# A change to a kernel

A Trainium2 kernel in raw Bass. Each change is traced through the code before it is run; then its result is given, and at the end why.

## The reference

~~~python
import numpy as np
import jax
import jax.numpy as jnp
def _softmax(x, axis=-1):
    return jax.nn.softmax(x, axis=axis)
def _gelu(x):
    return jax.nn.gelu(x, approximate=True)
def _silu(x):
    return jax.nn.silu(x)
def _sigmoid(x):
    return jax.nn.sigmoid(x)
def _layernorm(x, axis=-1, eps=1e-05):
    m = jnp.mean(x, axis=axis, keepdims=True)
    v = jnp.var(x, axis=axis, keepdims=True)
    return (x - m) / jnp.sqrt(v + eps)
def _scatter_add(tgt, idx, src, axis=0):
    return tgt.at[idx].add(src)
def _segment_sum(src, seg, n):
    return jax.ops.segment_sum(src, seg, n)
kernel_name = 'mk_cond_resid_d1_seqx_r2_a8e0ed'
def setup_inputs(seed: int=0):
    np.random.seed(seed)
    _w = jnp.asarray
    def _rec_inputs():
        import jax
        import jax.numpy as jnp
        _rk = jax.random.key(seed)
        x = -0.0001546 + 1 * jax.random.normal(jax.random.fold_in(_rk, 1), (8, 512, 512), jnp.float32)
        _lenS = 512 - jax.random.randint(jax.random.fold_in(_rk, 7), (8,), 0, max(1, 512 // 4) + 1, jnp.int32)
        _lenS2 = 512 - jax.random.randint(jax.random.fold_in(_rk, 8), (8,), 0, max(1, 512 // 4) + 1, jnp.int32)
        itok_B_1_98 = jax.random.randint(jax.random.fold_in(_rk, 11), (8,), 1, 99, jnp.int32)
        return (x, itok_B_1_98)
    x, itok_B_1_98 = _rec_inputs()
    def _L0_cond_setup():
        import jax, jax.numpy as jnp
        import numpy as np
        B = 128
        D = 512
        K = 100
        key = jax.random.key(seed)
        kx, kt, ks = jax.random.split(key, 3)
        x = jax.random.normal(kx, (B, D, D), dtype=jnp.float32)
        T = jax.random.normal(kt, (K, D, D), dtype=jnp.float32)
        fwd_steps = jax.random.randint(ks, (B,), 1, K + 1, dtype=jnp.int64)
        return {'x': x, 'fwd_steps': fwd_steps, 'T': T}
    _L0_cond_all = _L0_cond_setup()
    _L0_cond_in = {k: v for k, v in _L0_cond_all.items() if k in ('T',)}
    del _L0_cond_all
    return {'x': x, 'itok_B_1_98': itok_B_1_98, 'L0_cond_T': _L0_cond_in['T']}
def reference(x, itok_B_1_98, L0_cond_T):
    import jax
    import jax.numpy as jnp
    def _L0_cond_ref(x, fwd_steps, T):
        import jax, jax.numpy as jnp
        import numpy as np
        B = 128
        D = 512
        K = 100
        Tb = T[fwd_steps - 1]
        return jnp.einsum('bij,bjk->bik', Tb, x)
    x = x + _L0_cond_ref(x, itok_B_1_98, L0_cond_T)
    return x
_drawn_inputs = setup_inputs
def setup_inputs(seed=0):
    import zlib
    import numpy as np
    out = dict(_drawn_inputs(seed))
    spreads = {}
    factors = {}
    for name, (base, spread) in spreads.items():
        noise = np.random.default_rng([zlib.crc32(name.encode()), seed]).standard_normal(out[name].shape)
        drawn = base * np.exp(spread * noise) if base else spread * noise
        out[name] = jnp.asarray(drawn.astype(out[name].dtype))
    for name, factor in factors.items():
        out[name] = (out[name] * factor).astype(out[name].dtype)
    return out
~~~

## The kernel

This version passes the check below.

~~~python
import concourse.bass as bass
from concourse import mybir
from contextlib import ExitStack
def cond_resid(nc, x, itok, T, out):
    fp32 = mybir.dt.float32
    fp32r = mybir.dt.float32r
    ALU = mybir.AluOpType
    COPY = mybir.ActivationFunctionType.Copy
    B, D, _ = x.shape
    K = T.shape[0]
    P = 128
    N = D // P
    Q = 32
    G = P // Q
    UNITS = B * N
    PAIRS = UNITS // 2
    X_SLOTS, T_SLOTS, X_SETS, T_SETS, OUT_SLOTS = 4, 3, 3, 4, 2
    RADIX = 4096.0
    LEAN = 1.0 - 0.5 / RADIX
    BY_PE = [N, N - 1] + [1] * (B - 2)
    FIRST_X = [(0, 1), (1, 2), (2, 4)]
    WARM, REWARM = 4, 4
    HALVES = [slice(0, D // 2), slice(D // 2, D)]
    x_part = x.rearrange("b (p u) k -> b p u k", u=N)
    out_part = out.rearrange("b (p u) k -> b p u k", u=N)
    T_rows = T.rearrange("t (p n) j -> t p n j", n=N)
    T_part = T.rearrange("t (m q n) (g c) -> t n g q m c", n=N, q=Q, g=G)
    itok_row = itok.rearrange("(a b) -> a b", a=1)
    ctx = ExitStack()
    with ctx:
        sb = lambda name, shape, dt: ctx.enter_context(nc.sbuf_tensor(name, shape, dt))
        ps = lambda name, shape: ctx.enter_context(nc.psum_tensor(name, shape, fp32))
        sem = lambda name: ctx.enter_context(nc.semaphore(name))
        x_sb = [sb(f"x_sb{s}", [P, N, D], fp32) for s in range(X_SLOTS)]
        T_sb = [sb(f"T_sb{s}", [P, N, D], fp32) for s in range(T_SLOTS)]
        xH = [sb(f"xH{s}", [P, N, D], fp32r) for s in range(X_SETS)]
        xL = [sb(f"xL{s}", [P, N, D], fp32r) for s in range(X_SETS)]
        xD = [sb(f"xD{s}", [P, N, D], fp32r) for s in range(X_SETS)]
        TH_r = [sb(f"TH_r{s}", [P, 2, N, P], fp32r) for s in range(T_SETS)]
        TL = [sb(f"TL{s}", [P, 2, N, P], fp32r) for s in range(T_SETS)]
        TD_r = [sb(f"TD_r{s}", [P, 2, N, P], fp32r) for s in range(T_SETS)]
        out_sb = [sb(f"out_sb{s}", [P, N, D], fp32) for s in range(OUT_SLOTS)]
        eye = sb("eye", [P, P], fp32)
        itok_sb = sb("itok_sb", [1, B], itok.dtype)
        turned = ps("turned", [P, 2, N, P])
        xH_copy = ps("xH_copy", [P, 2, D])
        same = [ps(f"same{i}", [P, D]) for i in range(2)]
        diff = [ps(f"diff{i}", [P, D]) for i in range(2)]
        last_diff = [diff[(UNITS - 1) % 2], same[UNITS % 2]]
        eye_step = sem("eye_step")
        itok_loaded = sem("itok_loaded")
        x_loaded = [sem(f"x_loaded{s}") for s in range(X_SLOTS)]
        first_x_loaded = [sem(f"first_x_loaded{i}") for i in range(len(FIRST_X))]
        T_loaded = [[sem(f"T_loaded{s}_{n}") for n in range(N)] for s in range(T_SLOTS)]
        turned_by_pe = sem("turned_by_pe")
        turned_by_dve = sem("turned_by_dve")
        TH_ready = sem("TH_ready")
        TL_ready = sem("TL_ready")
        TD_ready = sem("TD_ready")
        xH_ready = sem("xH_ready")
        xH_copied = sem("xH_copied")
        first_xL_ready = sem("first_xL_ready")
        xL_ready = sem("xL_ready")
        xD_ready = sem("xD_ready")
        same_ready = sem("same_ready")
        seeded = sem("seeded")
        diff_ready = sem("diff_ready")
        last_diff_ready = sem("last_diff_ready")
        sum_ready = sem("sum_ready")
        stored = [sem(f"stored{s}") for s in range(OUT_SLOTS)]
        last_stored = sem("last_stored")
        block = ctx.enter_context(nc.Block())
        def single_units(k):
            return [2, 3] if k == 0 else []
        def T_pairs(k):
            return [p for p in {0: [], 1: [2, 3]}.get(k, [k + 2]) if p < PAIRS]
        def x_halves(k):
            return [h for h in [k + 2] if h < 2 * B]
        def xD_halves(k):
            return [h for h in [k + 1] if 2 <= h < 2 * B]
        def by_pe(U):
            return U % N < BY_PE[U // N]
        def turns_by_pe(U):
            return sum(by_pe(V) for V in range(U))
        def turns_by_dve(U):
            return U - turns_by_pe(U)
        def wait_turned(eng, U):
            eng.wait_ge(turned_by_pe, turns_by_pe(U))
            if turns_by_dve(U):
                eng.wait_ge(turned_by_dve, turns_by_dve(U))
        def T_transfers(b):
            if b == 0:
                return {0: (1, 1), 1: (2, 1), 2: (N, 1)}
            pe = BY_PE[b]
            return {n: (min(n + 2, pe), 1) for n in range(0, pe, 2)} | {n: (n + 1, G) for n in range(pe, N)}
        def wait_T_loaded(eng, U):
            b, n = U // N, U % N
            s = b % T_SLOTS
            first = max(f for f in T_transfers(b) if f <= n)
            count = sum(T_transfers(c)[first][1] for c in range(s, b + 1, T_SLOTS) if first in T_transfers(c))
            eng.wait_ge(T_loaded[s][first], 16 * count)
        def half(tiles, h):
            return tiles[h // 2 % X_SETS][:, 2 * (h % 2):2 * (h % 2) + 2]
        def load_x(eng, b, tiles=slice(0, N)):
            eng.dma_start(x_sb[b % X_SLOTS][:, tiles], x_part[b, :, tiles]).then_inc(x_loaded[b % X_SLOTS], 16)
        def load_T(eng, t, b):
            s = b % T_SLOTS
            for n, (end, pieces) in T_transfers(b).items():
                if pieces == 1:
                    eng.dma_start(T_sb[s][:, n:end], T_rows[bass.ds(t, 1), :, n:end].rearrange("a p n j -> (a p) n j")
                                  ).then_inc(T_loaded[s][n], 16)
                    continue
                for g in range(G):
                    eng.dma_start(T_sb[s][g * Q:(g + 1) * Q, n].rearrange("q (m c) -> q m c", m=G),
                                  T_part[bass.ds(t, 1), n, g].rearrange("a q m c -> (a q) m c")
                                  ).then_inc(T_loaded[s][n], 16)
        def store(eng, b, tiles, done, cols=slice(0, D)):
            eng.dma_start(out_part[b, :, tiles, cols], out_sb[b % OUT_SLOTS][:, tiles, cols]).then_inc(done, 16)
        @block.sync
        def _(sp):
            def matrix(entry):
                t = sp.value_load(entry) - 1
                t = t + (t < 0) * K
                t = t * (t > 0)
                t = t + (t > K - 1) * (K - 1 - t)
                return sp.snap(t, min_val=0, max_val=K - 1)
            t = matrix(itok_row[0:1, 0:1])
            load_T(sp, t, 0)
            load_x(sp, 1)
            sp.wait_ge(itok_loaded, 16)
            for b in range(1, T_SLOTS):
                load_T(sp, matrix(itok_sb[0:1, b:b + 1]), b)
            for b in range(B - 1):
                if b + T_SLOTS < B:
                    t = matrix(itok_sb[0:1, b + T_SLOTS:b + T_SLOTS + 1])
                    wait_turned(sp, (b + 1) * N)
                    load_T(sp, t, b + T_SLOTS)
                for n in (2, N):
                    sp.wait_ge(sum_ready, b * N + n)
                    store(sp, b, slice(n - 2, n), stored[b % OUT_SLOTS])
            sp.wait_ge(sum_ready, UNITS - 1)
            store(sp, B - 1, slice(N - 2, N - 1), last_stored)
            sp.wait_ge(sum_ready, UNITS + 1)
            store(sp, B - 1, slice(N - 1, N), last_stored, HALVES[1])
            sp.wait_ge(last_stored, 16 * 4)
            for s in range(OUT_SLOTS):
                sp.wait_ge(stored[s], 32 * ((B - 2 - s) // OUT_SLOTS + 1))
        @block.scalar
        def _(act):
            def cut_first_x(u):
                act.wait_ge(first_x_loaded[min(u, 2)], 16)
                nc.scalar.activation(xH[0][:, u], x_sb[0][:, u], COPY, scale=LEAN).then_inc(xH_ready, 1)
            def cut_x_half(h):
                b = h // 2
                act.wait_ge(x_loaded[b % X_SLOTS], 16 * ((b - 1) // X_SLOTS + 1))
                if b >= X_SETS:
                    act.wait_ge(same_ready, (b - X_SETS + 1) * N)
                i = 2 * (h % 2)
                nc.scalar.activation(half(xH, h), x_sb[b % X_SLOTS][:, i:i + 2], COPY, scale=LEAN).then_inc(xH_ready, 2)
            def copy_xH_half(h):
                act.wait_ge(xH_ready, 2 * h + 2)
                if h:
                    act.wait_ge(xD_ready, 2 * h)
                nc.scalar.activation(xH_copy[:], half(xH, h).bitcast(fp32), COPY).then_inc(xH_copied, 2)
            def cut_T(U):
                wait_turned(act, U + 1)
                if U >= 2:
                    act.wait_ge(TL_ready, U - 1)
                nc.scalar.activation(TH_r[U // 2][:, U % 2], turned[:, U % 2], COPY, scale=LEAN / RADIX).then_inc(TH_ready, 1)
            def cut_T_pair(p):
                wait_turned(act, 2 * p + 2)
                if p >= T_SETS:
                    act.wait_ge(same_ready, 2 * (p - T_SETS) + 2)
                    act.wait_ge(TD_ready, 2 * (p - T_SETS) + 2)
                nc.scalar.activation(TH_r[p % T_SETS][:], turned[:], COPY, scale=LEAN / RADIX).then_inc(TH_ready, 2)
            def seed(U):
                act.wait_ge(same_ready, U + 1)
                if U >= 2:
                    act.wait_ge(sum_ready, U - 1)
                if U < UNITS - 1:
                    nc.scalar.activation(diff[U % 2][:], same[U % 2][:], COPY, scale=-(RADIX + 1.0)).then_inc(seeded, 1)
                    return
                act.wait_ge(seeded, U)
                for bank, cols in zip(last_diff, HALVES):
                    nc.scalar.activation(bank[:, cols], same[U % 2][:, cols], COPY, scale=-(RADIX + 1.0)).then_inc(seeded, 1)
            for done, (u, end) in zip(first_x_loaded, FIRST_X):
                act.dma_start(x_sb[0][:, u:end], x_part[0, :, u:end]).then_inc(done, 16)
            act.dma_start(itok_sb[:], itok_row).then_inc(itok_loaded, 16)
            for u in range(N):
                cut_first_x(u)
            cut_T(0)
            copy_xH_half(0)
            cut_T(1)
            copy_xH_half(1)
            for k in range(PAIRS):
                b = k // 2
                seed(2 * k)
                for U in single_units(k)[:1]:
                    cut_T(U)
                x_first = k % 2 or k == 2
                if x_first:
                    for h in x_halves(k):
                        cut_x_half(h)
                for p in T_pairs(k)[:1]:
                    cut_T_pair(p)
                if not x_first:
                    for h in x_halves(k):
                        cut_x_half(h)
                if k % 2 == 0 and k and b + 2 < B:
                    if b >= 2:
                        act.wait_ge(sum_ready, (b - 1) * N)
                    load_x(act, b + 2)
                seed(2 * k + 1)
                for U in single_units(k)[1:]:
                    cut_T(U)
                for h in x_halves(k):
                    copy_xH_half(h)
                for p in T_pairs(k)[1:]:
                    cut_T_pair(p)
                if k == 0:
                    load_x(act, 2)
            act.wait_ge(sum_ready, (B - 1) * N + 2)
            store(act, B - 1, slice(0, 2), last_stored)
            act.wait_ge(sum_ready, UNITS)
            store(act, B - 1, slice(N - 1, N), last_stored, HALVES[0])
        @block.gpsimd
        def _(pool):
            nc.gpsimd.memset(eye[:], 0.0).then_inc(eye_step, 1)
            pool.wait_ge(eye_step, 1)
            nc.gpsimd.affine_select(out=eye[:], in_=eye[:], compare_op=ALU.not_equal, fill=1.0,
                                    base=0, pattern=[[-1, P]], channel_multiplier=1).then_inc(eye_step, 1)
            def cut_x_half(h):
                b, i = h // 2, 2 * (h % 2)
                pool.wait_ge(xH_ready, 2 * h + 2)
                nc.gpsimd.tensor_tensor(half(xL, h), x_sb[b % X_SLOTS][:, i:i + 2], half(xH, h).bitcast(fp32),
                                        ALU.subtract).then_inc(xL_ready, 2)
            def cut_T(U):
                pool.wait_ge(TL_ready, U + 1)
                nc.gpsimd.tensor_tensor(TD_r[U // 2][:, U % 2], TH_r[U // 2][:, U % 2].bitcast(fp32),
                                        TL[U // 2][:, U % 2].bitcast(fp32), ALU.subtract).then_inc(TD_ready, 1)
            def cut_T_pair(p):
                s = p % T_SETS
                pool.wait_ge(TL_ready, 2 * p + 2)
                if p >= T_SETS:
                    pool.wait_ge(diff_ready, 2 * (p - T_SETS) + 2)
                nc.gpsimd.tensor_tensor(TD_r[s][:], TH_r[s][:].bitcast(fp32), TL[s][:].bitcast(fp32), ALU.subtract
                                        ).then_inc(TD_ready, 2)
            cut_T(0)
            cut_T(1)
            for k in range(PAIRS):
                for U in single_units(k)[:1]:
                    cut_T(U)
                for h in x_halves(k):
                    cut_x_half(h)
                for U in single_units(k)[1:]:
                    cut_T(U)
                for p in T_pairs(k):
                    cut_T_pair(p)
        @block.vector
        def _(dve):
            def first_xL(u):
                dve.wait_ge(xH_ready, u + 1)
                nc.vector.tensor_tensor(xL[0][:, u], x_sb[0][:, u], xH[0][:, u].bitcast(fp32), ALU.subtract
                                        ).then_inc(first_xL_ready, 1)
            def cut_x_half(h):
                if h < 2:
                    dve.wait_ge(first_xL_ready, 2 * h + 2)
                else:
                    dve.wait_ge(xL_ready, 2 * h - N + 2)
                dve.wait_ge(xH_copied, 2 * h + 2)
                if h // 2 >= X_SETS:
                    dve.wait_ge(diff_ready, (h // 2 - X_SETS + 1) * N)
                nc.vector.scalar_tensor_tensor(half(xD, h), half(xL, h).bitcast(fp32), -RADIX, xH_copy[:],
                                               ALU.mult, ALU.add).then_inc(xD_ready, 2)
            def turn(U):
                b, n = U // N, U % N
                wait_T_loaded(dve, U)
                dve.wait_ge(TL_ready, U - 1)
                nc.vector.transpose(turned[:, U % 2].rearrange("p u (m q) -> p m u q", q=Q),
                                    T_sb[b % T_SLOTS][:, n].rearrange("p (m c u) -> p m u c", c=Q, u=N)
                                    ).then_inc(turned_by_dve, 1)
            def turn_pair(p):
                for U in (2 * p, 2 * p + 1):
                    if not by_pe(U):
                        turn(U)
            def cut_T(U):
                dve.wait_ge(TH_ready, U + 1)
                nc.vector.scalar_tensor_tensor(TL[U // 2][:, U % 2], TH_r[U // 2][:, U % 2].bitcast(fp32), -RADIX,
                                               turned[:, U % 2], ALU.mult, ALU.add).then_inc(TL_ready, 1)
            def cut_T_pair(p):
                s = p % T_SETS
                dve.wait_ge(TH_ready, 2 * p + 2)
                nc.vector.scalar_tensor_tensor(TL[s][:], TH_r[s][:].bitcast(fp32), -RADIX, turned[:],
                                               ALU.mult, ALU.add).then_inc(TL_ready, 2)
            def sum_up(U):
                b, n = U // N, U % N
                dve.wait_ge(diff_ready, U + 1)
                if n == 0 and b >= OUT_SLOTS:
                    dve.wait_ge(stored[b % OUT_SLOTS], 32 * (b // OUT_SLOTS))
                nc.vector.tensor_tensor(out_sb[b % OUT_SLOTS][:, n], x_sb[b % X_SLOTS][:, n], diff[U % 2][:],
                                        ALU.subtract).then_inc(sum_ready, 1)
            for u in range(N):
                first_xL(u)
            cut_T(0)
            cut_x_half(0)
            cut_T(1)
            cut_x_half(1)
            for k in range(PAIRS):
                for p in T_pairs(k)[:1]:
                    turn_pair(p)
                for h in xD_halves(k):
                    cut_x_half(h)
                if k:
                    sum_up(2 * k - 1)
                for U in single_units(k):
                    cut_T(U)
                for p in T_pairs(k)[:1]:
                    cut_T_pair(p)
                for p in T_pairs(k)[1:]:
                    turn_pair(p)
                sum_up(2 * k)
                for p in T_pairs(k)[1:]:
                    cut_T_pair(p)
            for i, cols in enumerate(HALVES):
                dve.wait_ge(last_diff_ready, i + 1)
                nc.vector.tensor_tensor(out_sb[(B - 1) % OUT_SLOTS][:, N - 1, cols], x_sb[(B - 1) % X_SLOTS][:, N - 1, cols],
                                        last_diff[i][:, cols], ALU.subtract).then_inc(sum_ready, 1)
        @block.tensor
        def _(pe):
            def warm_up():
                for i in range(2):
                    for j in range(N):
                        nc.tensor.matmul(diff[i][:, j * P:(j + 1) * P], eye[:], eye[:], start=(j == 0), stop=(j == N - 1))
                rewarm(WARM)
            def rewarm(times):
                for _ in range(times):
                    nc.tensor.matmul(same[1][:, 0:P], eye[:], eye[:], start=True, stop=True)
            def turn(U):
                s, n = U // N % T_SLOTS, U % N
                wait_T_loaded(pe, U)
                if U >= 2:
                    pe.wait_ge(TL_ready, U - 1)
                rows = T_sb[s][:, n].rearrange("p (c j) -> p j c", j=N)
                for j in range(N):
                    done = nc.tensor.transpose(turned[:, U % 2, j], rows[:, j], eye[:])
                done.then_inc(turned_by_pe, 1)
            def turn_pair(p):
                for U in (2 * p, 2 * p + 1):
                    if by_pe(U):
                        turn(U)
            def multiply_high(U):
                b, n = U // N, U % N
                p, i, s = U // 2 % T_SETS, U % 2, b % X_SETS
                if U >= 2:
                    pe.wait_ge(seeded, U - 1)
                pe.wait_ge(TH_ready, U + 1)
                for j in range(N):
                    if n == 0:
                        pe.wait_ge(xH_ready, b * N + j + 1)
                    nc.tensor.matmul(same[U % 2][:], TH_r[p][:, i, j], xH[s][:, j], start=(j == 0), stop=False)
            def multiply_low(U):
                b, n = U // N, U % N
                p, i, s = U // 2 % T_SETS, U % 2, b % X_SETS
                pe.wait_ge(TL_ready, U + 1)
                for j in range(N):
                    if n == 0 and b == 0:
                        pe.wait_ge(first_xL_ready, j + 1)
                    elif n == 0:
                        pe.wait_ge(xL_ready, (b - 1) * N + j + 1)
                    done = nc.tensor.matmul(same[U % 2][:], TL[p][:, i, j], xL[s][:, j], start=False, stop=(j == N - 1))
                done.then_inc(same_ready, 1)
            def multiply_diff(U):
                b, n = U // N, U % N
                p, i, s = U // 2 % T_SETS, U % 2, b % X_SETS
                pe.wait_ge(seeded, U + 1)
                pe.wait_ge(TD_ready, U + 1)
                for j in range(N):
                    if n == 0:
                        pe.wait_ge(xD_ready, b * N + j + 1)
                    done = nc.tensor.matmul(diff[U % 2][:], TD_r[p][:, i, j], xD[s][:, j], start=False,
                                            stop=(j == N - 1), skip_group_check=True)
                done.then_inc(diff_ready, 1)
            def multiply_last_diff(U):
                p, i, s = U // 2 % T_SETS, U % 2, U // N % X_SETS
                pe.wait_ge(seeded, U + 2)
                pe.wait_ge(TD_ready, U + 1)
                for bank, cols in zip(last_diff, HALVES):
                    for j in range(N):
                        done = nc.tensor.matmul(bank[:, cols], TD_r[p][:, i, j], xD[s][:, j, cols], start=False,
                                                stop=(j == N - 1), skip_group_check=True)
                    done.then_inc(last_diff_ready, 1)
            pe.wait_ge(eye_step, 2)
            warm_up()
            turn(0)
            rewarm(REWARM)
            for k in range(PAIRS):
                multiply_high(2 * k)
                if k == 0:
                    turn(1)
                multiply_low(2 * k)
                for U in single_units(k)[:1]:
                    turn(U)
                for p in T_pairs(k)[:1]:
                    if k != 2:
                        turn_pair(p)
                if k:
                    multiply_diff(2 * k - 1)
                if k == 2:
                    turn_pair(T_pairs(k)[0])
                multiply_high(2 * k + 1)
                multiply_low(2 * k + 1)
                for U in single_units(k)[1:]:
                    turn(U)
                multiply_diff(2 * k)
                for p in T_pairs(k)[1:]:
                    turn_pair(p)
            multiply_last_diff(UNITS - 1)
def kernel(x, itok_B_1_98, L0_cond_T):
    import numpy as np
    import concourse.bacc as bacc
    from concourse.bass_utils import run_bass_kernel_spmd
    nc = bacc.Bacc("TRN2", target_bir_lowering=False, num_devices=1)
    arrays, args = {}, []
    for name, a in (("x", x), ("itok", itok_B_1_98), ("T", L0_cond_T)):
        arrays[name] = np.ascontiguousarray(a)
        args.append(nc.dram_tensor(name, arrays[name].shape, mybir.dt.from_np(arrays[name].dtype),
                                   kind="ExternalInput").ap())
    out = nc.dram_tensor("out", arrays["x"].shape, mybir.dt.float32, kind="ExternalOutput").ap()
    cond_resid(nc, *args, out)
    return run_bass_kernel_spmd(nc, [arrays], core_ids=[0]).results[0]["out"]
~~~

## The check

Each version is built for the chip and then run in the instruction-level simulator with its race detector on. The run must end, and the outputs must be finite and agree with the reference within bounds. A version can fail by a data race, a semaphore race, a deadlock, NaN or inf, wrong values, a read of memory that it has not written, or a refusal by the build. The simulator fills memory that was never written with NaN and refuses most reads of bytes that still belong to an earlier tile. The race detector takes semaphore waits and drains, with what follows from them, as order. Queue order serves between TensorE's matmuls and transposes, except in the row-tile case below; on another engine it does not order a compute instruction's write after an earlier compute instruction's read, whatever the distance. It also counts as data races, when nothing orders them, two engines on one PSUM bank and 32-partition quadrant, reads included; two matmuls from different row tiles of one tiling mode into one bank and quadrant; and two Pool instructions in which different Q7 cores both read or both write the same 16 partitions, the cores being counted from each operand's start partition. A wait on an engine's compute instruction covers its earlier compute instructions. Most reads of SBUF or PSUM bytes last written under another tensor's name are refused, padding included.

## Change 1, to the kernel above

~~~diff
--- before.py
+++ after.py
@@ -17,9 +17,10 @@
     X_SLOTS, T_SLOTS, X_SETS, T_SETS, OUT_SLOTS = 4, 3, 3, 4, 2
     RADIX = 4096.0
     LEAN = 1.0 - 0.5 / RADIX
-    BY_PE = [N, N - 1] + [1] * (B - 2)
+    BY_PE = [N, N - 1] + [0] * (B - 2)
+    FLAT_SLOTS = 2
     FIRST_X = [(0, 1), (1, 2), (2, 4)]
-    WARM, REWARM = 4, 4
+    WARM, REWARM = 7, 3
     HALVES = [slice(0, D // 2), slice(D // 2, D)]
     x_part = x.rearrange("b (p u) k -> b p u k", u=N)
     out_part = out.rearrange("b (p u) k -> b p u k", u=N)
@@ -42,6 +43,7 @@
         out_sb = [sb(f"out_sb{s}", [P, N, D], fp32) for s in range(OUT_SLOTS)]
         eye = sb("eye", [P, P], fp32)
         itok_sb = sb("itok_sb", [1, B], itok.dtype)
+        T_flat = [sb(f"T_flat{s}", [P, D], fp32) for s in range(FLAT_SLOTS)]
         turned = ps("turned", [P, 2, N, P])
         xH_copy = ps("xH_copy", [P, 2, D])
         same = [ps(f"same{i}", [P, D]) for i in range(2)]
@@ -52,6 +54,7 @@
         x_loaded = [sem(f"x_loaded{s}") for s in range(X_SLOTS)]
         first_x_loaded = [sem(f"first_x_loaded{i}") for i in range(len(FIRST_X))]
         T_loaded = [[sem(f"T_loaded{s}_{n}") for n in range(N)] for s in range(T_SLOTS)]
+        flattened = sem("flattened")
         turned_by_pe = sem("turned_by_pe")
         turned_by_dve = sem("turned_by_dve")
         TH_ready = sem("TH_ready")
@@ -80,6 +83,9 @@
             return [h for h in [k + 1] if 2 <= h < 2 * B]
         def by_pe(U):
             return U % N < BY_PE[U // N]
+        flat_pairs = list(range(2 * len([n for n in BY_PE if n]), PAIRS))
+        def flattens(k):
+            return [p for p in {0: [], 1: [4], 2: [5, 6]}.get(k, [k + 4]) if p in flat_pairs]
         def turns_by_pe(U):
             return sum(by_pe(V) for V in range(U))
         def turns_by_dve(U):
@@ -162,6 +168,14 @@
                 if h:
                     act.wait_ge(xD_ready, 2 * h)
                 nc.scalar.activation(xH_copy[:], half(xH, h).bitcast(fp32), COPY).then_inc(xH_copied, 2)
+            def flatten(p):
+                U, i = 2 * p + 1, flat_pairs.index(p)
+                wait_T_loaded(act, U)
+                if i >= FLAT_SLOTS:
+                    act.wait_ge(turned_by_dve, turns_by_dve(2 * flat_pairs[i - FLAT_SLOTS] + 2))
+                nc.scalar.activation(T_flat[i % FLAT_SLOTS].rearrange("p (m u c) -> p m u c", m=G, u=N),
+                                     T_sb[U // N % T_SLOTS][:, U % N].rearrange("p (m c u) -> p m u c", c=Q, u=N), COPY
+                                     ).then_inc(flattened, 1)
             def cut_T(U):
                 wait_turned(act, U + 1)
                 if U >= 2:
@@ -197,15 +211,10 @@
                 seed(2 * k)
                 for U in single_units(k)[:1]:
                     cut_T(U)
-                x_first = k % 2 or k == 2
-                if x_first:
-                    for h in x_halves(k):
-                        cut_x_half(h)
+                for h in x_halves(k):
+                    cut_x_half(h)
                 for p in T_pairs(k)[:1]:
                     cut_T_pair(p)
-                if not x_first:
-                    for h in x_halves(k):
-                        cut_x_half(h)
                 if k % 2 == 0 and k and b + 2 < B:
                     if b >= 2:
                         act.wait_ge(sum_ready, (b - 1) * N)
@@ -219,6 +228,8 @@
                     cut_T_pair(p)
                 if k == 0:
                     load_x(act, 2)
+                for p in flattens(k):
+                    flatten(p)
             act.wait_ge(sum_ready, (B - 1) * N + 2)
             store(act, B - 1, slice(0, 2), last_stored)
             act.wait_ge(sum_ready, UNITS)
@@ -274,10 +285,15 @@
                                                ALU.mult, ALU.add).then_inc(xD_ready, 2)
             def turn(U):
                 b, n = U // N, U % N
-                wait_T_loaded(dve, U)
+                if U % 2 and U // 2 in flat_pairs:
+                    i = flat_pairs.index(U // 2)
+                    dve.wait_ge(flattened, i + 1)
+                    rows = T_flat[i % FLAT_SLOTS].rearrange("p (m u c) -> p m u c", m=G, u=N)
+                else:
+                    wait_T_loaded(dve, U)
+                    rows = T_sb[b % T_SLOTS][:, n].rearrange("p (m c u) -> p m u c", c=Q, u=N)
                 dve.wait_ge(TL_ready, U - 1)
-                nc.vector.transpose(turned[:, U % 2].rearrange("p u (m q) -> p m u q", q=Q),
-                                    T_sb[b % T_SLOTS][:, n].rearrange("p (m c u) -> p m u c", c=Q, u=N)
+                nc.vector.transpose(turned[:, U % 2].rearrange("p u (m q) -> p m u q", q=Q), rows
                                     ).then_inc(turned_by_dve, 1)
             def turn_pair(p):
                 for U in (2 * p, 2 * p + 1):
~~~

### Trace

**Step 1. The hunks, in order.**
- Constants: `BY_PE = [4, 3, 0, 0, 0, 0, 0, 0]`. `FLAT_SLOTS = 2` is new. `WARM, REWARM` go from 4, 4 to 7, 3.
- `T_flat`: two SBUF tensors of [128, 512] fp32.
- Semaphore `flattened`.
- Helpers `flat_pairs` and `flattens(k)`.
- ACT `flatten(p)` reads `T_sb`, writes `T_flat` and increments `flattened`.
- ACT loop: `cut_x_half` always comes before `cut_T_pair`, and `flatten` runs at the end of each trip.
- DVE `turn`: odd units of flat pairs read `T_flat` after waiting on `flattened`. The others are as before.

**Step 2. Index sets.** B=8, N=4, UNITS=32, PAIRS=16. `flat_pairs = list(range(2 * len(...), PAIRS))` has len 2, so it holds 4..15. `flattens`: k=1 gives [4], k=2 gives [5, 6], k=3 gives [7], up to k=11 giving [15]. Each pair appears once and in order, so the i-th increment of `flattened` belongs to index i. `T_pairs`: k=2 gives [4], k=13 gives [15].

**Step 3. Do the load counts follow the new BY_PE?** For b≥2, pe=0, so `T_transfers` is {0,1,2,3}, each with 4 pieces. For b=1 it is {0:(2,1), 2:(3,1), 3:(4,4)}.
- Unit 9 (b=2, s=2, first=1): 4 pieces, wait 64.
- Unit 12 (b=3, s=0, first=0): 1+4=5, wait 80.
- Unit 19 (b=4, s=1, first=3): 4+4=8, wait 128.
- Unit 31 (b=7, s=1, first=3): c=1,4,7 give 12, wait 192.

Each equals everything issued so far on that semaphore, so a partial fill cannot satisfy it.

**Step 4. Is unit n=0 laid out correctly for the DVE?** `T_part[..., n, g]` puts row m·128+q·4+n, columns g·128+c, on partition g·32+q. This holds for any n, zero included. The DVE transposes 32×32 blocks, and output block m at column u lands at position m·32+q. This is output row p·4+n on p = m·32+q, which is what `out_part` stores. The values are right.

**Step 5. Does `T_flat` hold what the transpose expects?** ACT writes the view `p (m u c)` from `T_sb` viewed as `p (m c u) -> p m u c`. Both are [128, 4, 4, 32]. The DVE reads the same `p m u c` view, so it receives the element sequence it used to take with stride 4. COPY with the default scale keeps fp32. All 512 columns are written, so no unwritten bytes are read. Input and output are SBUF on ACT, at most three free dimensions.

**Step 6. Is `.rearrange` legal on `T_flat[i % FLAT_SLOTS]`, a tensor handle rather than an indexed access pattern?** Other uses in the kernel index first, as in `T_sb[s][:, n].rearrange`. The language description shows `tensor.rearrange(...)` directly beside `tensor[:, 0:128]`, which supports the form. A small residual risk remains.

**Step 7. `T_flat` reuse.** `flatten(6)` has i=2 and waits for `turned_by_dve` ≥ `turns_by_dve(10)` = 10−7 = 3, which is units 7, 8 and 9. Unit 9 is the last reader of slot 0. `flatten(15)`, i=11, waits for `turns_by_dve(28)` = 21, which covers unit 27, reader of slot 1. In the read direction, `dve.wait_ge(flattened, i + 1)` precedes each transpose. Both directions are ordered by waits.

**Step 8. Can SP overwrite `T_sb` under ACT's read?** Batch 5 replaces batch 2 after `wait_turned(sp, 12)`: PE 7, DVE 5. DVE turn 5 is unit 11, which waited for `flattened` ≥ 2, which follows ACT's reads of units 9 and 11. The chain also puts ACT's `T_loaded` waits before the next increments of those semaphores, so the dropped DVE wait opens no semaphore race.

**Step 9. The `turned` banks.** `turned` is 4096 bytes, one bank per parity. Unit 8 is now written by the DVE in bank 0, after `TL_ready` ≥ 7. `TL_ready` reaches 8 only after pair 3 was cut by the DVE, which itself waited for `TH_ready` 8. So ACT's reads, the DVE's own earlier reads and PE's write of unit 6 all precede it. ACT's next read waits for PE 7 and, for pair 4, DVE 3. PE no longer touches these banks after unit 6. No collision exists.

**Step 10. What did the reordered ACT cut depend on?** At k=6 the half is h=8, b=4, writing `xH[1]`. It waits for `x_loaded[0]` ≥ 16, from the load issued at k=4, and `same_ready` ≥ 8.
- PE's reads of batch 1 are covered. So is Pool's subtraction, since `multiply_low(4)` waited for `xL_ready`.
- ACT's own earlier read in `copy_xH_half(2)` is ordered through `xH_copied`, the DVE's xD and `act.wait_ge(xD_ready, 2 * h)` at copy 7, which is 14.
- Pool's overwrite of `xL` inherits the same chain.

`cut_T_pair` keeps its own waits for all readers. The move loses no order.

**Step 11. Deadlock, first trips.** At ACT k=2, `flatten(5)` needs batch 2, which SP loads before its loop. `flatten(6)` needs batch 3 (SP trip 0, after PE turns 0..3) and the turn of unit 9. Unit 9 is first in DVE k=2 and needs `flattened` 1, issued at ACT k=1, and `TL_ready` 8, whose TH comes from ACT k=1 before that flatten. DVE k=1 ends on `diff_ready` 3, which PE reaches with ACT seeds 0..3. Nothing waits on ACT k=3.

**Step 12. Deadlock, middle and last.** At ACT k, `flatten(k+4)` waits for the turn of pair k+2 at the start of DVE k. This needs `flattened` from ACT k−2 or earlier, TL of pair k+1 and `sum_up(2k-2)`. PE reaches that with seeds of trip k−1. For loads, batch 5 on SP follows `sum_ready` 8, reached by `sum_up(7)` in DVE k=4, while `flatten(10)` runs at ACT k=6. At k=11, `flatten(15)` needs batch 7: SP after `sum_ready` 16, in DVE k=8. From k=12 no flatten remains, and DVE k=13 uses the last one. The earlier `cut_x_half` at even k waits only for an x load issued two trips before and for `same_ready` 2k−4. The graph stays acyclic.

**Step 13. Warm-up.** `rewarm` writes only `same[1]` on PE. `multiply_high(1)` begins with start=True over the bank, clearing the bits as the Trainium skill's PSUM page describes. The full-width bits in `diff` come from the unchanged loop.

**Step 14. Space.** 32768 + 24576 + 73728 + 49152 + 16384 + 512 + about 32 + 4096 = 201248 bytes, against about 212992 usable by the Trainium skill's SBUF page. It fits with over 11 KiB free. PSUM is unchanged at eight banks.

**Step 15. Weighing.** No race, cycle or layout error was found. The riskiest new access is ACT's read of `T_sb` against SP's reload. It is closed by `dve.wait_ge(flattened, i + 1)` in front of the turn that SP's `wait_turned` counts. `T_flat` reuse is closed by the `turned_by_dve` wait. The remaining doubt is the handle's `.rearrange`. The forecast is that the version passes.

Verdict before the run: it passes the check (chance of passing: 90 in 100).

### Result

The version passed the check. It also gave the right result on a Trainium2 chip.

## Why change 1 passed

A near version failed with a data race:

~~~text
RaceCondition: Single-core race (core 0)
READ(T_flat0) without proper synchronization with prior op WRITE(T_flat0) which is Activation instruction #27, but this READ is only synchronized with Activation instructions through #26.
Prior Instruction I-875 : ACT Activation wait:S[T_loaded2_1]>=64 out=[dt.float32@T_flat0_set:[[512, 128], [1, 512]]] in=[dt.float32@T_sb2_set+512:[[2048, 128], [128, 4], [1, 4], [4, 32]], 0, 1, 0] func=ActivationFunctionType.Copy  update:S[flattened]++1
[cut]
~~~

From that version to this one:

~~~diff
--- before.py
+++ after.py
@@ -86,5 +86,5 @@
         flat_pairs = list(range(2 * len([n for n in BY_PE if n]), PAIRS))
         def flattens(k):
-            return [p for p in {1: [4], 2: [5, 6]}.get(k, [k + 4]) if p in flat_pairs]
+            return [p for p in {0: [], 1: [4], 2: [5, 6]}.get(k, [k + 4]) if p in flat_pairs]
         def turns_by_pe(U):
             return sum(by_pe(V) for V in range(U))
~~~

The place easiest to break is the count on `flattened`. The DVE waits with `dve.wait_ge(flattened, i + 1)`, which names the right copy only if each flat pair is flattened once, in order. The line that secures this is `{0: [], 1: [4], 2: [5, 6]}.get(k, [k + 4])`: trip 0 gives nothing, trip 1 gives pair 4, trip 2 gives pairs 5 and 6, and so on to pair 15 in trip 11.

The near version lacks `0: []`, so trip 0 falls to the default `[k + 4]`, also pair 4. Pair 4 is then flattened in trips 0 and 1. Unit 9's turn waits for `flattened` 1, which the first copy meets, while the second still writes `T_flat0`.

The message fits. The write reads `T_sb2_set+512` after `T_loaded2_1` ≥ 64, which is unit 9. Counting ACT's DMAs, #27 is the trip 1 copy. #26 is the cut of pair 3, whose completion reaches the DVE through `TH_ready`. The reader is likely the turn of unit 9; the message does not name it. The rule, that a wait covers an engine's instructions only up to the one it proves finished, comes from the check and the message.

Reuse of a slot is held by `act.wait_ge(turned_by_dve, ...)`, and reload of `T_sb` by SP's `wait_turned` after the turns that waited on `flattened`.

The trace in hindsight. The forecast was right. Step 2 decided it: "Each pair appears once and in order". Steps 7 and 8 closed slot reuse and reload.

Step 11 is false in "DVE k=1 ends on `diff_ready` 3": that trip ends with the cut of pair 3, waiting for `TH_ready` 8. Also "with ACT seeds 0..3": `multiply_diff(2)` waits for `seeded` 3, so seeds 0 to 2. It is false too in "Unit 9 is first in DVE k=2": `turn_pair(4)` turns unit 8 first, now also on the DVE, and unit 9 second. Unit 8 waits for its loads and for `TL_ready` 7, so no cycle follows.

Step 12 is false in "`flattened` from ACT k−2 or earlier" at k=3: `flatten(7)` waits for the turn of pair 5, flattened in trip 2, which is k−1. ACT program order still puts it first, so no cycle follows.

The result settles Step 6's doubt: `.rearrange` on the tensor handle builds.

To carry over. When a new producer is scheduled by a dict with a `.get` default and its consumer waits for a running count, list what every trip yields, trip 0 included, and check that each item is produced exactly once and in the consumer's order.
